# A change to a kernel

A Trainium2 kernel in raw Bass for eight cores. Each change is traced through the code before it is run; then its result is given, and at the end why.

## The inputs

From the reference program:

~~~python
kernel_name = 'mk_xattn_ffn_d2_seqx_r8_8f30dc'
~~~

The reference program's inputs, by name, type and shape, before any split over the cores:

~~~text
x: float32 [8, 128, 512]
ctx_4096: float32 [8, 128, 512]
mask_Bx1x4096_ff1: float32 [8, 1, 512]
mask_1x1xSxS2_ff0: float32 [1, 1, 128, 128]
L0_xattn_Wq: float32 [64, 128]
L0_xattn_bq: float32 [64]
L0_xattn_Wk: float32 [64, 128]
L0_xattn_bk: float32 [64]
L0_xattn_Wv: float32 [64, 128]
L0_xattn_bv: float32 [64]
L0_xattn_Wo: float32 [128, 64]
L0_xattn_bo: float32 [128]
L0_ffn_w_gate: float32 [1376, 512]
L0_ffn_w_up: float32 [1376, 512]
L0_ffn_w_down: float32 [512, 1376]
L1_xattn_Wq: float32 [4096, 512]
L1_xattn_Wk: float32 [1024, 512]
L1_xattn_Wv: float32 [1024, 512]
L1_xattn_Wo: float32 [512, 4096]
L1_xattn_q_norm_w: float32 [128]
L1_xattn_k_norm_w: float32 [128]
L1_ffn_w12: float32 [1024, 512]
L1_ffn_b12: float32 [1024]
L1_ffn_w3: float32 [512, 512]
L1_ffn_b3: float32 [512]
~~~

## The kernel

This version passes the check below. Parts that the changes do not touch are left out, as marked.

~~~python
from contextlib import ExitStack
import concourse.bass as bass
from concourse import mybir
F32 = mybir.dt.float32
FR = mybir.dt.float32r
ACT = mybir.ActivationFunctionType
ALU = mybir.AluOpType
AX_X = mybir.AxisListType.X
CORES = 8
P = 128
D = 512
KC = D // P
EPS = 1e-5
H0, DH0 = 8, 8
E0 = H0 * DH0
STACK = 32
NPATCH = D // P
MASKED = -1e30
KVH, GROUP, HD = 8, 4, 128
INTER = 1376
NBLK = -(-INTER // D)
LASTW = INTER - (NBLK - 1) * D
STREAM = (["k0", "k1", "v0", "g0", "u0", "g1", "u1", "d0", "g2", "u2", "d1", "d2", "v1", "q0", "q1"]
          + [n for g in range(2, KVH) for n in ([f"q{g}"] + [f"o{g - 3}"] * (g > 2))]
          + [f"o{g}" for g in range(KVH - 3, KVH)] + ["G", "U", "D"])
AT = {name: i for i, name in enumerate(STREAM)}
WHOLE = ("k0", "k1", "v0", "v1")
WIDTH = {"g2": LASTW, "u2": LASTW}
PARTS = {"d2": -(-LASTW // P)}
STAGES, SPLITS = 10, 4
SPLIT = [n for n in STREAM if n not in WHOLE]
SPLIT_AT = {name: i for i, name in enumerate(SPLIT)}
def units():
    out = []
    for name in SPLIT:
        n = PARTS.get(name, KC)
        out += [(name, 0, 2), (name, 2, n)]
    return out
UNITS = units()
def done_count(name, part=None):
    return max([i + 1 for i, (n, a, b) in enumerate(UNITS)
                if n == name and (part is None or a <= part < b)], default=0)
def used(name):
    return AT[name] + 1
def turned_parts(n):
    return n + 1 + (n >= NBLK - 1)
DOWN = ["d0", "d1", "d2"]
GATE = ["g0", "g1", "g2"]
UP = ["u0", "u1", "u2"]
HALF = D // 2
BIAS_STEPS = (3, 4, 5)
STEPS = KVH + 3
AHEAD = (1, 1, 1, 2, 2, 2, 2, 1, 2, 2, 0)
def share(n, i, of):
    return n * (i + 1) // of - n * i // of
def wait(eng, sem, value):
    if value > 0:
        eng.wait_ge(sem, value)
def build(nc, A, out):
    with ExitStack() as ctx:
        def alloc(stack):
            return lambda name, shape, dt=F32: stack.enter_context(nc.sbuf_tensor(name, shape, dt))
        ps = ctx.enter_context(nc.psum_tensor("ps", [P, 8, 512], F32))
        g_ = alloc(ctx)
        with nc.sbuf_tensor("stage", [P, STAGES, KC, D], F32) as stage:
            pass
        w_lo = g_("w_lo", [P, STAGES, KC, D], FR)
        w_hi = g_("w_hi", [P, SPLITS, KC, D], FR)
        x = g_("x", [P, D])
        xn = g_("xn", [P, D])
        hT_hi = g_("hT_hi", [P, KC, P], FR)
        hT_lo = g_("hT_lo", [P, KC, P], FR)
        ctxT = g_("ctxT", [P, KC, P])
        ident = g_("ident", [P, P])
        neghalf = g_("neghalf", [P, KVH])
# ... lines 76 to 122 left out
        with ExitStack() as l1:
# ... lines 124 to 127 left out
            bias_lo = a_("bias_lo", [1, 3 * D], FR)
            silu = a_("silu", [P, 2, D])
            gated = a_("gated", [P, 2, D])
            gT_hi = a_("gT_hi", [P, 2, KC, P], FR)
            gT_lo = a_("gT_lo", [P, 2, KC, P], FR)
            q_sq = a_("q_sq", [P, GROUP, HD])
            q_norm = a_("q_norm", [P, 2, GROUP, HD])
            qT = a_("qT", [P, 2, GROUP, P])
# ... lines 136 to 140 left out
            den = a_("den", [P, 2, GROUP])
            rden = a_("rden", [P, 2, GROUP])
            pT = a_("pT", [P, 2, GROUP, P])
            oT_hi = a_("oT_hi", [P, 2, GROUP, P], FR)
            oT_lo = a_("oT_lo", [P, 2, GROUP, P], FR)
        names = """x_in early_in ctxT_in ctx_in mask_in late_in att_in out_written
            ident_zero ident_ready const_ready
            hi_ready lo_ready chunk_used
            ln_step ln_rstd xn_ready ln_turned hT_hi_ready hT_lo_ready
            col_ready wst_hi_ready wst_lo_ready factor_ready maskb_ready xh_ready xl_ready
            stack_done neghi_ready stack_ready v0_done v0_ready vaug_ready
            s0_done max0_ready sub0_ready exp0_ready t0_done t0_ready t0_last_ready pv0_done rden0_ready o0_ready
            oT0_done gelu_ready gelhi_ready gello_ready wo0_hi_ready wo0_lo_ready wo0_done delta0_ready x_ready
            k_copied v_copied ksq_ready ksum_ready kvar_ready krstd_ready knorm_ready kT_done kT_copied
            half_done silu_ready gated_ready g_turned gT_hi_ready gT_lo_ready
            sq_ready qsum_ready qvar_ready rq_ready qnorm_ready q_turned qT_ready
            s_done masked_ready negmax_ready exp_ready rden_ready pn_ready p_turned pT_ready
            pv_done oT_hi_ready oT_lo_ready
            bias_hi_ready bias_lo_ready""".split()
        S = {n: ctx.enter_context(nc.semaphore(n)) for n in names}
        w_in = [ctx.enter_context(nc.semaphore(f"w_in{i}")) for i in range(STAGES)]
        STACKS = ((1, 6), (0, 7), (2, 5), (3, 4))
        T0_BANK = 4
        KV_BANK, PV0_BANK, WO0_BANK, OT0_BANK = 6, 7, 4, 5
        LN_BANK, GT_BANK, DOWN_BANK = 5, 6, 7
        KT_BANKS = 4, 5
        G1T_BANKS = 6, 4
        QT_BANK, S_BANK, PT_BANK, OT_BANK, WO_BANK = 2, 3, 4, 5, 6
        scores0 = ps[:, 0:4, :].rearrange("p a (s n) -> p a s n", s=4)
        pv0 = ps[:, PV0_BANK, 0:4 * H0 * (DH0 + 1)].rearrange("p (a h e) -> p a h e", a=NPATCH, h=H0)
        def heads(bank, n=GROUP):
            return ps[:, bank].rearrange("p (h d) -> p h d", h=n)
        def slot_of(name):
            return AT[name] % STAGES
        def chunk_in(eng, name):
            eng.wait_ge(w_in[slot_of(name)], 16 * (AT[name] // STAGES + 1))
        def low_maker(eng, V):
            todo = iter(UNITS)
            def lo(n):
                for _ in range(n):
                    name, a, b = next(todo)
                    eng.wait_ge(S["hi_ready"], done_count(name, b - 1))
                    at, s, w = slot_of(name), SPLIT_AT[name] % SPLITS, WIDTH.get(name, D)
                    V.tensor_tensor(w_lo[:, at, a:b, :w], stage[:, at, a:b, :w], w_hi[:, s, a:b, :w].bitcast(F32),
                                    ALU.subtract).then_inc(S["lo_ready"], 1)
            return lo
        block = ctx.enter_context(nc.Block())
        @block.sync
        def _(sp):
            sp.dma_start(x[:], A["x"]).then_inc(S["x_in"], 16)
            for dst, src in ((wst_in[:], A["wst"]), (stack_col[:, 0:6], A["stack_col"]),
                             (mask_sel_in[:], A["mask_sel"]), (mask_row[:], A["mask"])):
                sp.dma_start(dst, src).then_inc(S["early_in"], 16)
            sp.dma_start(ctxT[:], A["ctxT"]).then_inc(S["ctxT_in"], 16)
            def chunk_load(c):
                name = STREAM[c]
                if c >= STAGES:
                    sp.wait_ge(S["chunk_used"], c - STAGES + 1)
                n, w = PARTS.get(name, KC), WIDTH.get(name, D)
                sp.dma_start(stage[:, slot_of(name), 0:n, :w], A["weights"][c, :, 0:n, :w])\
                  .then_inc(w_in[slot_of(name)], 16)
            chunk_load(0)
            sp.dma_start(ctx_nat[:], A["ctx"]).then_inc(S["ctx_in"], 16)
            for dst, src in ((wv0[:], A["wv0"]), (bv0[:], A["bv0"].partition_broadcast(P)), (wo0_in[:], A["wo0"]),
                             (bo0[:], A["bo0"]), (norm_w[:, 0:2], A["norm_w"]),
                             (mask_b[:], A["mask"].rearrange("a s -> (a s)").partition_broadcast(P))):
                sp.dma_start(dst, src).then_inc(S["late_in"], 16)
            for c in range(1, STAGES):
                chunk_load(c)
            for c in range(STAGES, len(STREAM)):
                if STREAM[c] == "q0":
                    sp.wait_ge(S["x_ready"], 1)
                    sp.dma_start(mask1[:], A["mask1"]).then_inc(S["att_in"], 16)
                    sp.dma_start(bias_in[:], A["bias"]).then_inc(S["att_in"], 16)
                chunk_load(c)
            sp.wait_ge(S["x_ready"], 4)
            sp.dma_start(out, x[:]).then_inc(S["out_written"], 16)
            sp.wait_ge(S["out_written"], 16)
        @block.gpsimd
        def _(pool):
            V = nc.gpsimd
            V.memset(neghalf[:], -0.5).then_inc(S["const_ready"], 1)
            V.memset(ident[:], 0.0).then_inc(S["ident_zero"], 1)
            V.memset(ones[:], 1.0).then_inc(S["const_ready"], 1)
            V.memset(v_aug[:], 1.0).then_inc(S["vaug_ready"], 1)
            pool.wait_ge(S["ident_zero"], 1)
            V.affine_select(out=ident[:], in_=ident[:], compare_op=ALU.not_equal, fill=1.0, base=0,
                            pattern=[[-1, P]], channel_multiplier=1).then_inc(S["ident_ready"], 1)
            def ln_power(i):
                pool.wait_ge(S["ln_step"], 3 * i + 3)
                V.tensor_tensor(rstd[:], vareps[:], neghalf[:, 0:1], ALU.pow).then_inc(S["ln_rstd"], 1)
            pool.wait_ge(S["const_ready"], 2)
            ln_power(0)
            pool.wait_ge(S["wo0_hi_ready"], 1)
            V.tensor_tensor(wo0_lo[:], wo0_in[:], wo0_hi[:].bitcast(F32), ALU.subtract).then_inc(S["wo0_lo_ready"], 1)
            ln_power(1)
            pool.wait_ge(S["k_copied"], 2)
            V.tensor_tensor(k_norm[:], k_raw[:], k_raw[:], ALU.mult).then_inc(S["ksq_ready"], 1)
            pool.wait_ge(S["kvar_ready"], 1)
            V.tensor_tensor(krstd[:], kvar[:], neghalf[:], ALU.pow).then_inc(S["krstd_ready"], 1)
            pool.wait_ge(S["krstd_ready"], 1)
            V.tensor_tensor(k_norm[:], k_raw[:], krstd[:].unsqueeze(2).broadcast_to([P, KVH, HD]), ALU.mult)\
             .then_inc(S["knorm_ready"], 1)
            ln_power(2)
            for s in range(STEPS):
                if s < KVH:
                    pool.wait_ge(S["qvar_ready"], s + 1)
                    V.tensor_tensor(rq[:], qvar[:], neghalf[:, 0:GROUP], ALU.pow).then_inc(S["rq_ready"], 1)
                if 1 <= s <= KVH:
                    g = s - 1
                    pool.wait_ge(S["rden_ready"], g + 1)
                    V.tensor_tensor(prob[:, g % 2], prob[:, g % 2],
                                    rden[:, g % 2].unsqueeze(2).broadcast_to([P, GROUP, P]), ALU.mult)\
                     .then_inc(S["pn_ready"], 1)
                if s in BIAS_STEPS:
                    i = BIAS_STEPS.index(s)
                    cols = slice(i * D, (i + 1) * D)
                    pool.wait_ge(S["bias_hi_ready"], i + 1)
                    V.tensor_tensor(bias_lo[:, cols], bias_in[:, cols], bias_hi[:, cols].bitcast(F32), ALU.subtract)\
                     .then_inc(S["bias_lo_ready"], 1)
            ln_power(3)
        @block.scalar
        def _(act):
            def copy(o, i):
                return nc.scalar.activation(o, i, ACT.Copy)
            todo = iter(UNITS)
            def hi(n):
                for _ in range(n):
                    name, a, b = next(todo)
                    chunk_in(act, name)
                    if SPLIT_AT[name] >= SPLITS:
                        act.wait_ge(S["chunk_used"], AT[SPLIT[SPLIT_AT[name] - SPLITS]] + 1)
                    s, w = SPLIT_AT[name] % SPLITS, WIDTH.get(name, D)
                    copy(w_hi[:, s, a:b, :w], stage[:, slot_of(name), a:b, :w]).then_inc(S["hi_ready"], 1)
            act.wait_ge(S["early_in"], 16 * 4)
            copy(wst_hi[:], wst_in[:]).then_inc(S["wst_hi_ready"], 1)
            copy(mask_sel[:], mask_sel_in[:]).then_inc(S["wst_hi_ready"], 1)
            act.wait_ge(S["xn_ready"], 1)
            copy(xn0_hi[:], xn[:]).then_inc(S["xh_ready"], 1)
            act.wait_ge(S["col_ready"], 1)
# ... lines 281 to 284 left out
            def kv_copy(i):
                act.wait_ge(S["chunk_used"], used(WHOLE[i]))
                dst = (k_raw, v)[i // 2][:, 4 * (i % 2):4 * (i % 2) + 4]
                copy(dst, heads(KV_BANK)).then_inc(S[("k_copied", "v_copied")[i // 2]], 1)
            def exp0(u):
                q, half = divmod(u, 2)
                act.wait_ge(S["sub0_ready"], u + 1)
                w = work0[:, q, 2 * half:2 * half + 2]
                nc.scalar.activation(w, w, ACT.Exp, scale=float(DH0) ** -0.5).then_inc(S["exp0_ready"], 1)
            def evac_t0(u):
                q, half = divmod(u, 2)
                for j in range(2):
                    act.wait_ge(S["t0_done"], 2 * u + j + 1)
                    wait(act, S["pv0_done"], 4 * (q - 1) + 2 * half + j + 1)
                    copy(pT0[:, 2 * half + j], heads(T0_BANK + j)).then_inc(S["t0_ready"], 1)
            act.wait_ge(S["late_in"], 16 * 6)
            copy(wo0_hi[:], wo0_in[:]).then_inc(S["wo0_hi_ready"], 1)
            exp0(0)
            hi(1)
            evac_t0(0)
            exp0(1)
            hi(1)
            exp0(2)
            evac_t0(1)
            kv_copy(0)
            hi(1)
            exp0(3)
            evac_t0(2)
            hi(3)
            act.wait_ge(S["oT0_done"], 1)
            nc.scalar.activation(gel[:], ps[:, OT0_BANK, 0:2 * P].rearrange("p (s n) -> p s n", s=2), ACT.Gelu)\
              .then_inc(S["gelu_ready"], 1)
            act.wait_ge(S["gelu_ready"], 1)
            copy(gel_hi[:], gel[:]).then_inc(S["gelhi_ready"], 1)
            kv_copy(1)
            hi(2)
            def ln_high(i):
                act.wait_ge(S["ln_turned"], i)
                copy(hT_hi[:], heads(LN_BANK)).then_inc(S["hT_hi_ready"], 1)
            def gate(n, bank, w=D):
                act.wait_ge(S["chunk_used"], used(GATE[n]))
                wait(act, S["gated_ready"], n - 1)
                nc.scalar.activation(silu[:, n % 2, :w], ps[:, bank, :w], ACT.Silu).then_inc(S["silu_ready"], 1)
            def gated_high(n, parts=KC, rows=P):
                act.wait_ge(S["g_turned"], n + 1)
                if n >= 2:
                    act.wait_ge(S["chunk_used"], used(DOWN[n - 2]))
                m = parts if rows == P else parts - 1
                last = copy(gT_hi[:, n % 2, 0:m], heads(GT_BANK)[:, 0:m])
                if rows < P:
                    last.then_inc(S["gT_hi_ready"], 1)
                    last = copy(gT_hi[:rows, n % 2, m], heads(GT_BANK)[:rows, m])
                last.then_inc(S["gT_hi_ready"], 1)
            ln_high(1)
            kv_copy(2)
            gate(0, 0)
            hi(2)
            gated_high(0)
            gate(1, 2)
            hi(6)
            gate(2, 0, LASTW)
            gated_high(1)
            hi(2)
            gated_high(2, PARTS["d2"], LASTW % P)
            for n in range(2):
                act.wait_ge(S["kT_done"], n + 1)
                nc.scalar.activation(kT[:, 4 * n:4 * n + 4], heads(KT_BANKS[n]), ACT.Copy, scale=norm_w[:, 2:3])\
                  .then_inc(S["kT_copied"], 1)
            hi(4)
            ln_high(2)
            kv_copy(3)
            hi(2)
            for s in range(STEPS):
                n = 2 * AHEAD[s]
                if 1 <= s <= KVH:
                    g = s - 1
                    act.wait_ge(S["q_turned"], g + 1)
                    wait(act, S["s_done"], g - 1)
                    copy(qT[:, g % 2], heads(QT_BANK)).then_inc(S["qT_ready"], 1)
                if s <= KVH:
                    hi(share(n, 0, 4))
                if s < KVH:
                    act.wait_ge(S["chunk_used"], used(f"q{s}"))
                    wait(act, S["qsum_ready"], s)
                    nc.scalar.activation(q_sq[:], heads(s % 2), ACT.Square).then_inc(S["sq_ready"], 1)
                if s <= KVH:
                    hi(share(n, 1, 4))
                if s in BIAS_STEPS:
                    i = BIAS_STEPS.index(s)
                    cols = slice(i * D, (i + 1) * D)
                    act.wait_ge(S["att_in"], 32)
                    copy(bias_hi[:, cols], bias_in[:, cols]).then_inc(S["bias_hi_ready"], 1)
                    if s == BIAS_STEPS[-1]:
# ... lines 378 to 384 left out
                if 2 <= s <= KVH + 1:
                    g = s - 2
                    act.wait_ge(S["pv_done"], g + 1)
                    if g >= 2:
                        act.wait_ge(S["chunk_used"], used(f"o{g - 2}"))
                    copy(oT_hi[:, g % 2], heads(OT_BANK)).then_inc(S["oT_hi_ready"], 1)
                hi(share(n, 2, 4) + share(n, 3, 4) if s <= KVH else n)
            ln_high(3)
            for j in range(2):
                act.wait_ge(*((S["half_done"], 1) if j == 0 else (S["chunk_used"], used("G"))))
                nc.scalar.activation(silu[:, j, :HALF], ps[:, j, :HALF], ACT.Silu).then_inc(S["silu_ready"], 1)
                act.wait_ge(S["g_turned"], NBLK + j + 1)
                copy(gT_hi[:, 0, 2 * j:2 * j + 2], heads(G1T_BANKS[j])[:, 0:2]).then_inc(S["gT_hi_ready"], 1)
        @block.vector
        def _(dve):
            V = nc.vector
            lo = low_maker(dve, V)
            def layer_norm(i, between=lambda: None):
                wait(dve, S["x_ready"], i)
                V.bn_stats(stats[:], x[:]).then_inc(S["ln_step"], 1)
                dve.wait_ge(S["ln_step"], 3 * i + 1)
                V.bn_aggr(meanvar[:], stats[:]).then_inc(S["ln_step"], 1)
                dve.wait_ge(S["ln_step"], 3 * i + 2)
                V.tensor_scalar(vareps[:], meanvar[:, 1:2], EPS, None, ALU.add).then_inc(S["ln_step"], 1)
                between()
                dve.wait_ge(S["ln_rstd"], i + 1)
                V.tensor_scalar(xn[:], x[:], meanvar[:, 0:1], rstd[:], ALU.subtract, ALU.mult).then_inc(S["xn_ready"], 1)
            def ln_low(i):
                dve.wait_ge(S["hT_hi_ready"], i)
                V.tensor_tensor(hT_lo[:], heads(LN_BANK), hT_hi[:].bitcast(F32), ALU.subtract)\
                 .then_inc(S["hT_lo_ready"], 1)
            dve.wait_ge(S["x_in"], 16)
            def early():
                dve.wait_ge(S["early_in"], 16 * 4)
# ... lines 419 to 435 left out
            def soft0(u):
                q, half = divmod(u, 2)
                s = ps[:, 2 * half:2 * half + 2].rearrange("p a (s n) -> p (a s) n", n=P)
                dve.wait_ge(S["s0_done"], u + 1)
                V.tensor_reduce(smax0[:, u], s, AX_X, ALU.max).then_inc(S["max0_ready"], 1)
                dve.wait_ge(S["max0_ready"], u + 1)
                V.tensor_tensor(work0[:, q, 2 * half:2 * half + 2].rearrange("p a s n -> p (a s) n"), s,
                                smax0[:, u].unsqueeze(2).broadcast_to([P, 8, P]), ALU.subtract)\
                 .then_inc(S["sub0_ready"], 1)
            def evac_t0(u):
                q, half = divmod(u, 2)
                for j in range(2):
                    dve.wait_ge(S["t0_done"], 2 * u + j + 1)
                    wait(dve, S["pv0_done"], 4 * (q - 1) + 2 * half + j + 1)
                    V.tensor_copy(pT0[:, 2 * half + j], heads(T0_BANK + j)).then_inc(S["t0_last_ready"], 1)
            def out0():
                dve.wait_ge(S["pv0_done"], 8)
                V.reciprocal(rden0[:].unsqueeze(3), pv0[:, :, :, DH0:DH0 + 1]).then_inc(S["rden0_ready"], 1)
                dve.wait_ge(S["rden0_ready"], 1)
                V.tensor_tensor(o_tile[:].rearrange("p s (h e) -> p s h e", e=DH0), pv0[:, :, :, 0:DH0],
                                rden0[:].unsqueeze(3).broadcast_to([P, NPATCH, H0, DH0]), ALU.mult)\
                 .then_inc(S["o0_ready"], 1)
# ... lines 458 to 465 left out
            soft0(1)
            soft0(2)
            soft0(3)
            lo(4)
            evac_t0(3)
            out0()
            V.tensor_scalar(norm_w[:, 2:3], norm_w[:, 0:1], norm_w[:, 1:2], float(HD) ** -0.5,
                            ALU.mult, ALU.mult).then_inc(S["factor_ready"], 1)
            lo(2)
            dve.wait_ge(S["gelhi_ready"], 1)
            V.tensor_tensor(gel_lo[:], gel[:], gel_hi[:].bitcast(F32), ALU.subtract).then_inc(S["gello_ready"], 1)
            dve.wait_ge(S["wo0_done"], 1)
            V.scalar_tensor_tensor(mask_b[:], ps[:, WO0_BANK], bo0[:], mask_b[:], ALU.add, ALU.mult)\
# ... lines 479 to 481 left out
            def gate_up(n, bank, w=D):
                dve.wait_ge(S["silu_ready"], n + 1)
                dve.wait_ge(S["chunk_used"], used(UP[n]))
                wait(dve, S["g_turned"], n - 1)
                V.tensor_tensor(gated[:, n % 2, :w], ps[:, bank, :w], silu[:, n % 2, :w], ALU.mult)\
                 .then_inc(S["gated_ready"], 1)
            def gated_low(n, parts=KC, rows=P):
                dve.wait_ge(S["gT_hi_ready"], turned_parts(n))
                m = parts if rows == P else parts - 1
                last = V.tensor_tensor(gT_lo[:, n % 2, 0:m], heads(GT_BANK)[:, 0:m],
                                       gT_hi[:, n % 2, 0:m].bitcast(F32), ALU.subtract)
                if rows < P:
                    last.then_inc(S["gT_lo_ready"], 1)
                    last = V.tensor_tensor(gT_lo[:rows, n % 2, m], heads(GT_BANK)[:rows, m],
                                           gT_hi[:rows, n % 2, m].bitcast(F32), ALU.subtract)
                last.then_inc(S["gT_lo_ready"], 1)
            def add_to_x(bank, last):
                dve.wait_ge(S["chunk_used"], used(last))
                V.tensor_tensor(x[:], x[:], ps[:, bank], ALU.add).then_inc(S["x_ready"], 1)
            layer_norm(1)
            lo(2)
            ln_low(1)
            gate_up(0, 1)
            lo(2)
            gated_low(0)
            dve.wait_ge(S["ksq_ready"], 1)
            V.tensor_reduce(ksum[:], k_norm[:], AX_X, ALU.add).then_inc(S["ksum_ready"], 1)
            dve.wait_ge(S["ksum_ready"], 1)
            V.tensor_scalar(kvar[:], ksum[:], 1.0 / HD, EPS, ALU.mult, ALU.add).then_inc(S["kvar_ready"], 1)
            gate_up(1, 3)
            lo(4)
            gated_low(1)
            lo(2)
            gate_up(2, 1, LASTW)
            gated_low(2, PARTS["d2"], LASTW % P)
            lo(4)
            add_to_x(DOWN_BANK, "d2")
            layer_norm(2)
            ln_low(2)
            lo(4)
            dve.wait_ge(S["att_in"], 32)
            for s in range(STEPS):
                n = 2 * AHEAD[s]
                if 2 <= s <= KVH + 1:
                    g = s - 2
                    dve.wait_ge(S["p_turned"], g + 1)
                    wait(dve, S["pv_done"], g - 1)
                    V.tensor_copy(pT[:, g % 2], heads(PT_BANK)).then_inc(S["pT_ready"], 1)
                if s < KVH:
                    lo(share(n, 0, 4))
                    dve.wait_ge(S["sq_ready"], s + 1)
                    V.tensor_reduce(qsum[:], q_sq[:], AX_X, ALU.add).then_inc(S["qsum_ready"], 1)
                    dve.wait_ge(S["qsum_ready"], s + 1)
                    wait(dve, S["rq_ready"], s)
                    V.tensor_scalar(qvar[:], qsum[:], 1.0 / HD, EPS, ALU.mult, ALU.add).then_inc(S["qvar_ready"], 1)
                if 1 <= s <= KVH:
# ... lines 538 to 545 left out
                if s < KVH:
                    dve.wait_ge(S["rq_ready"], s + 1)
                    wait(dve, S["q_turned"], s - 1)
                    V.tensor_tensor(q_norm[:, s % 2], heads(s % 2), rq[:].unsqueeze(2).broadcast_to([P, GROUP, HD]),
                                    ALU.mult).then_inc(S["qnorm_ready"], 1)
                if s <= KVH:
                    lo(share(n, 1, 4) + (share(n, 0, 4) if s == KVH else 0))
                if 1 <= s <= KVH:
                    dve.wait_ge(S["exp_ready"], g + 1)
                    V.reciprocal(rden[:, g % 2], den[:, g % 2]).then_inc(S["rden_ready"], 1)
                if 2 <= s <= KVH + 1:
                    g = s - 2
                    dve.wait_ge(S["oT_hi_ready"], g + 1)
                    if g >= 2:
                        dve.wait_ge(S["chunk_used"], used(f"o{g - 2}"))
                    V.tensor_tensor(oT_lo[:, g % 2], heads(OT_BANK), oT_hi[:, g % 2].bitcast(F32), ALU.subtract)\
                     .then_inc(S["oT_lo_ready"], 1)
                lo(share(n, 2, 4) + share(n, 3, 4) if s <= KVH else n)
            add_to_x(WO_BANK, f"o{KVH - 1}")
            layer_norm(3)
            ln_low(3)
            for j in range(2):
                dve.wait_ge(S["silu_ready"], NBLK + j + 1)
                dve.wait_ge(*((S["half_done"], 2) if j == 0 else (S["chunk_used"], used("U"))))
                V.tensor_tensor(gated[:, j, :HALF], ps[:, 2 + j, :HALF], silu[:, j, :HALF], ALU.mult)\
                 .then_inc(S["gated_ready"], 1)
                dve.wait_ge(S["gT_hi_ready"], turned_parts(NBLK - 1) + j + 1)
                V.tensor_tensor(gT_lo[:, 0, 2 * j:2 * j + 2], heads(G1T_BANKS[j])[:, 0:2],
                                gT_hi[:, 0, 2 * j:2 * j + 2].bitcast(F32), ALU.subtract).then_inc(S["gT_lo_ready"], 1)
            add_to_x(DOWN_BANK, "D")
        @block.tensor
        def _(pe):
            T = nc.tensor
            def three(o, s_hi, s_lo, m_hi, m_lo, start, stop):
                T.matmul(o, s_hi, m_hi, start=start, stop=False)
                T.matmul(o, s_hi, m_lo, start=False, stop=False)
                return T.matmul(o, s_lo, m_hi, start=False, stop=stop)
            def part(name, p, o, s_hi, s_lo, start, stop, cols=None):
                pe.wait_ge(S["hi_ready"], done_count(name, p))
                pe.wait_ge(S["lo_ready"], done_count(name, p))
                at, s, w, rows = slot_of(name), SPLIT_AT[name] % SPLITS, WIDTH.get(name, D), s_hi.shape[0]
                cols = cols or slice(0, w)
                last = three(o, s_hi, s_lo, w_hi[:rows, s, p, cols], w_lo[:rows, at, p, cols], start, stop)
                if p == PARTS.get(name, KC) - 1 and cols.stop == w:
                    last.then_inc(S["chunk_used"], 1)
                return last
            def kv(name, p):
# ... lines 593 to 603 left out
            def turn(bank, src, n=KC, w=P):
                for k in range(n):
                    last = T.transpose(heads(bank)[:, k], src(k), ident[:])
                return last
# ... lines 608 to 691 left out
            def ln_turn(i):
                pe.wait_ge(S["xn_ready"], i + 1)
                turn(LN_BANK, lambda k: xn[:, k * P:(k + 1) * P]).then_inc(S["ln_turned"], 1)
            def ln_wait(i):
                pe.wait_ge(S["hT_lo_ready"], i)
            def project(name, bank, parts=range(KC), start=True):
                w = WIDTH.get(name, D)
                for k in parts:
                    part(name, k, ps[:, bank, :w], hT_hi[:, k], hT_lo[:, k], start and k == 0, k == KC - 1)
            def turn_gated(n, w=D):
                pe.wait_ge(S["gated_ready"], n + 1)
                if n:
                    pe.wait_ge(S["gT_lo_ready"], turned_parts(n - 1))
                for k in range(-(-w // P)):
                    cols = min(P, w - k * P)
                    last = T.transpose(heads(GT_BANK)[:cols, k], gated[:, n % 2, k * P:k * P + cols], ident[:])
                last.then_inc(S["g_turned"], 1)
            def down(n, start, stop, w=D):
                pe.wait_ge(S["gT_lo_ready"], turned_parts(n))
                parts = -(-w // P)
                for k in range(parts):
                    rows = min(P, w - k * P)
                    part(DOWN[n], k, ps[:, DOWN_BANK], gT_hi[:rows, n % 2, k], gT_lo[:rows, n % 2, k],
                         start and k == 0, stop and k == parts - 1)
            ln_turn(1)
            kv("v0", 3)
# ... lines 718 to 740 left out
            for s in range(STEPS):
                def output(parts):
                    for h in parts:
                        part(f"o{s - 3}", h, ps[:, WO_BANK], oT_hi[:, (s - 3) % 2, h], oT_lo[:, (s - 3) % 2, h],
                             s == 3 and h == 0, s == STEPS - 1 and h == GROUP - 1)
                if s < KVH:
                    project(f"q{s}", s % 2, range(KC if s == 1 else 2))
# ... lines 748 to 765 left out
                        T.matmul(o, ones_r[:], bias_hi[:, cols], start=True, stop=False)
                        T.matmul(o, ones_r[:], bias_lo[:, cols], start=False, stop=False)
                if s >= 3:
                    pe.wait_ge(S["oT_lo_ready"], s - 2)
                if s > KVH:
                    output(range(2))
                if 1 <= s <= KVH:
# ... lines 773 to 780 left out
                if 2 <= s <= KVH + 1:
                    g = s - 2
                    if g == 0:
                        pe.wait_ge(S["v_copied"], 2)
                    pe.wait_ge(S["pT_ready"], g + 1)
                    wait(pe, S["oT_lo_ready"], g)
                    T.matmul(ps[:, OT_BANK], v[:, g], pT[:, g % 2].rearrange("p h n -> p (h n)"), start=True, stop=True)\
                     .then_inc(S["pv_done"], 1)
                if s >= 3:
                    output(range(2, GROUP))
            ln_turn(3)
            ln_wait(3)
            def half_project(name, bank, j):
                for k in range(KC):
                    last = part(name, k, ps[:, bank, :HALF], hT_hi[:, k], hT_lo[:, k], False, k == KC - 1,
                                slice(j * HALF, (j + 1) * HALF))
                if j == 0:
                    last.then_inc(S["half_done"], 1)
            def half_turn(j):
                pe.wait_ge(S["gated_ready"], NBLK + j + 1)
                for k in range(2):
                    last = T.transpose(heads(G1T_BANKS[j])[:, k], gated[:, j, k * P:(k + 1) * P], ident[:])
                last.then_inc(S["g_turned"], 1)
            def half_down(j):
                pe.wait_ge(S["gT_lo_ready"], turned_parts(NBLK - 1) + j + 1)
                for k in range(2 * j, 2 * j + 2):
                    part("D", k, ps[:, DOWN_BANK], gT_hi[:, 0, k], gT_lo[:, 0, k], False, k == KC - 1)
            half_project("G", 0, 0)
            half_project("U", 2, 0)
            half_project("G", 1, 1)
# ... lines 811 to 815 left out
def kernel(**inputs):
# ... lines 817 to 844 left out
    def put(name, w, row, col):
        block = w.T[row:row + D, col:col + D]
        for k in range(-(-block.shape[0] // P)):
            b = block[k * P:(k + 1) * P]
            weights[AT[name], :b.shape[0], k, :b.shape[1]] = b
# ... lines 850 to 887 left out
    A = {n[3:]: nc.dram_tensor(n, v.shape, mybir.dt.from_np(v.dtype), kind="ExternalInput").ap()
         for n, v in feeds[0].items()}
    out = nc.dram_tensor("out_0", (P, D), F32, kind="ExternalOutput").ap()
# ... lines 891 to 894 left out
~~~

## The check

Each version is built for the chip and then run in the instruction-level simulator with its race detector on. The run must end, and the outputs must be finite and agree with the reference within bounds. A version can fail by a data race, a semaphore race, a deadlock, NaN or inf, wrong values, a read of memory that it has not written, or a refusal by the build. The simulator fills memory that was never written with NaN and refuses most reads of bytes that still belong to an earlier tile.

## Change 1, to the kernel above

~~~diff
--- before.py
+++ after.py
@@ -27,19 +27,7 @@
 WHOLE = ("k0", "k1", "v0", "v1")
 WIDTH = {"g2": LASTW, "u2": LASTW}
 PARTS = {"d2": -(-LASTW // P)}
-STAGES, SPLITS = 10, 4
-SPLIT = [n for n in STREAM if n not in WHOLE]
-SPLIT_AT = {name: i for i, name in enumerate(SPLIT)}
-def units():
-    out = []
-    for name in SPLIT:
-        n = PARTS.get(name, KC)
-        out += [(name, 0, 2), (name, 2, n)]
-    return out
-UNITS = units()
-def done_count(name, part=None):
-    return max([i + 1 for i, (n, a, b) in enumerate(UNITS)
-                if n == name and (part is None or a <= part < b)], default=0)
+STAGES = 13
 def used(name):
     return AT[name] + 1
 def turned_parts(n):
@@ -50,9 +38,6 @@
 HALF = D // 2
 BIAS_STEPS = (3, 4, 5)
 STEPS = KVH + 3
-AHEAD = (1, 1, 1, 2, 2, 2, 2, 1, 2, 2, 0)
-def share(n, i, of):
-    return n * (i + 1) // of - n * i // of
 def wait(eng, sem, value):
     if value > 0:
         eng.wait_ge(sem, value)
@@ -62,14 +47,10 @@
             return lambda name, shape, dt=F32: stack.enter_context(nc.sbuf_tensor(name, shape, dt))
         ps = ctx.enter_context(nc.psum_tensor("ps", [P, 8, 512], F32))
         g_ = alloc(ctx)
-        with nc.sbuf_tensor("stage", [P, STAGES, KC, D], F32) as stage:
-            pass
-        w_lo = g_("w_lo", [P, STAGES, KC, D], FR)
-        w_hi = g_("w_hi", [P, SPLITS, KC, D], FR)
+        stage = g_("stage", [P, STAGES, KC, D])
         x = g_("x", [P, D])
         xn = g_("xn", [P, D])
-        hT_hi = g_("hT_hi", [P, KC, P], FR)
-        hT_lo = g_("hT_lo", [P, KC, P], FR)
+        hT = g_("hT", [P, KC, P])
         ctxT = g_("ctxT", [P, KC, P])
         ident = g_("ident", [P, P])
         neghalf = g_("neghalf", [P, KVH])
@@ -128,8 +109,7 @@
             bias_lo = a_("bias_lo", [1, 3 * D], FR)
             silu = a_("silu", [P, 2, D])
             gated = a_("gated", [P, 2, D])
-            gT_hi = a_("gT_hi", [P, 2, KC, P], FR)
-            gT_lo = a_("gT_lo", [P, 2, KC, P], FR)
+            gT = a_("gT", [P, 2, KC, P])
             q_sq = a_("q_sq", [P, GROUP, HD])
             q_norm = a_("q_norm", [P, 2, GROUP, HD])
             qT = a_("qT", [P, 2, GROUP, P])
@@ -141,21 +121,20 @@
             den = a_("den", [P, 2, GROUP])
             rden = a_("rden", [P, 2, GROUP])
             pT = a_("pT", [P, 2, GROUP, P])
-            oT_hi = a_("oT_hi", [P, 2, GROUP, P], FR)
-            oT_lo = a_("oT_lo", [P, 2, GROUP, P], FR)
+            oT = a_("oT", [P, 2, GROUP, P])
         names = """x_in early_in ctxT_in ctx_in mask_in late_in att_in out_written
             ident_zero ident_ready const_ready
-            hi_ready lo_ready chunk_used
-            ln_step ln_rstd xn_ready ln_turned hT_hi_ready hT_lo_ready
+            chunk_used
+            ln_step ln_rstd xn_ready ln_turned hT_ready
             col_ready wst_hi_ready wst_lo_ready factor_ready maskb_ready xh_ready xl_ready
             stack_done neghi_ready stack_ready v0_done v0_ready vaug_ready
             s0_done max0_ready sub0_ready exp0_ready t0_done t0_ready t0_last_ready pv0_done rden0_ready o0_ready
             oT0_done gelu_ready gelhi_ready gello_ready wo0_hi_ready wo0_lo_ready wo0_done delta0_ready x_ready
             k_copied v_copied ksq_ready ksum_ready kvar_ready krstd_ready knorm_ready kT_done kT_copied
-            half_done silu_ready gated_ready g_turned gT_hi_ready gT_lo_ready
+            half_done silu_ready gated_ready g_turned gT_ready
             sq_ready qsum_ready qvar_ready rq_ready qnorm_ready q_turned qT_ready
             s_done masked_ready negmax_ready exp_ready rden_ready pn_ready p_turned pT_ready
-            pv_done oT_hi_ready oT_lo_ready
+            pv_done oT_ready
             bias_hi_ready bias_lo_ready""".split()
         S = {n: ctx.enter_context(nc.semaphore(n)) for n in names}
         w_in = [ctx.enter_context(nc.semaphore(f"w_in{i}")) for i in range(STAGES)]
@@ -174,16 +153,6 @@
             return AT[name] % STAGES
         def chunk_in(eng, name):
             eng.wait_ge(w_in[slot_of(name)], 16 * (AT[name] // STAGES + 1))
-        def low_maker(eng, V):
-            todo = iter(UNITS)
-            def lo(n):
-                for _ in range(n):
-                    name, a, b = next(todo)
-                    eng.wait_ge(S["hi_ready"], done_count(name, b - 1))
-                    at, s, w = slot_of(name), SPLIT_AT[name] % SPLITS, WIDTH.get(name, D)
-                    V.tensor_tensor(w_lo[:, at, a:b, :w], stage[:, at, a:b, :w], w_hi[:, s, a:b, :w].bitcast(F32),
-                                    ALU.subtract).then_inc(S["lo_ready"], 1)
-            return lo
         block = ctx.enter_context(nc.Block())
         @block.sync
         def _(sp):
@@ -263,15 +232,6 @@
         def _(act):
             def copy(o, i):
                 return nc.scalar.activation(o, i, ACT.Copy)
-            todo = iter(UNITS)
-            def hi(n):
-                for _ in range(n):
-                    name, a, b = next(todo)
-                    chunk_in(act, name)
-                    if SPLIT_AT[name] >= SPLITS:
-                        act.wait_ge(S["chunk_used"], AT[SPLIT[SPLIT_AT[name] - SPLITS]] + 1)
-                    s, w = SPLIT_AT[name] % SPLITS, WIDTH.get(name, D)
-                    copy(w_hi[:, s, a:b, :w], stage[:, slot_of(name), a:b, :w]).then_inc(S["hi_ready"], 1)
             act.wait_ge(S["early_in"], 16 * 4)
             copy(wst_hi[:], wst_in[:]).then_inc(S["wst_hi_ready"], 1)
             copy(mask_sel[:], mask_sel_in[:]).then_inc(S["wst_hi_ready"], 1)
@@ -300,75 +260,60 @@
             act.wait_ge(S["late_in"], 16 * 6)
             copy(wo0_hi[:], wo0_in[:]).then_inc(S["wo0_hi_ready"], 1)
             exp0(0)
-            hi(1)
             evac_t0(0)
             exp0(1)
-            hi(1)
             exp0(2)
             evac_t0(1)
             kv_copy(0)
-            hi(1)
             exp0(3)
             evac_t0(2)
-            hi(3)
             act.wait_ge(S["oT0_done"], 1)
             nc.scalar.activation(gel[:], ps[:, OT0_BANK, 0:2 * P].rearrange("p (s n) -> p s n", s=2), ACT.Gelu)\
               .then_inc(S["gelu_ready"], 1)
             act.wait_ge(S["gelu_ready"], 1)
             copy(gel_hi[:], gel[:]).then_inc(S["gelhi_ready"], 1)
             kv_copy(1)
-            hi(2)
-            def ln_high(i):
+            def ln_evac(i):
                 act.wait_ge(S["ln_turned"], i)
-                copy(hT_hi[:], heads(LN_BANK)).then_inc(S["hT_hi_ready"], 1)
+                copy(hT[:], heads(LN_BANK)).then_inc(S["hT_ready"], 1)
             def gate(n, bank, w=D):
                 act.wait_ge(S["chunk_used"], used(GATE[n]))
                 wait(act, S["gated_ready"], n - 1)
                 nc.scalar.activation(silu[:, n % 2, :w], ps[:, bank, :w], ACT.Silu).then_inc(S["silu_ready"], 1)
-            def gated_high(n, parts=KC, rows=P):
+            def gated_evac(n, parts=KC, rows=P):
                 act.wait_ge(S["g_turned"], n + 1)
                 if n >= 2:
                     act.wait_ge(S["chunk_used"], used(DOWN[n - 2]))
                 m = parts if rows == P else parts - 1
-                last = copy(gT_hi[:, n % 2, 0:m], heads(GT_BANK)[:, 0:m])
+                last = copy(gT[:, n % 2, 0:m], heads(GT_BANK)[:, 0:m])
                 if rows < P:
-                    last.then_inc(S["gT_hi_ready"], 1)
-                    last = copy(gT_hi[:rows, n % 2, m], heads(GT_BANK)[:rows, m])
-                last.then_inc(S["gT_hi_ready"], 1)
-            ln_high(1)
+                    last.then_inc(S["gT_ready"], 1)
+                    last = copy(gT[:rows, n % 2, m], heads(GT_BANK)[:rows, m])
+                last.then_inc(S["gT_ready"], 1)
+            ln_evac(1)
             kv_copy(2)
             gate(0, 0)
-            hi(2)
-            gated_high(0)
+            gated_evac(0)
             gate(1, 2)
-            hi(6)
             gate(2, 0, LASTW)
-            gated_high(1)
-            hi(2)
-            gated_high(2, PARTS["d2"], LASTW % P)
+            gated_evac(1)
+            gated_evac(2, PARTS["d2"], LASTW % P)
             for n in range(2):
                 act.wait_ge(S["kT_done"], n + 1)
                 nc.scalar.activation(kT[:, 4 * n:4 * n + 4], heads(KT_BANKS[n]), ACT.Copy, scale=norm_w[:, 2:3])\
                   .then_inc(S["kT_copied"], 1)
-            hi(4)
-            ln_high(2)
+            ln_evac(2)
             kv_copy(3)
-            hi(2)
             for s in range(STEPS):
-                n = 2 * AHEAD[s]
                 if 1 <= s <= KVH:
                     g = s - 1
                     act.wait_ge(S["q_turned"], g + 1)
                     wait(act, S["s_done"], g - 1)
                     copy(qT[:, g % 2], heads(QT_BANK)).then_inc(S["qT_ready"], 1)
-                if s <= KVH:
-                    hi(share(n, 0, 4))
                 if s < KVH:
                     act.wait_ge(S["chunk_used"], used(f"q{s}"))
                     wait(act, S["qsum_ready"], s)
                     nc.scalar.activation(q_sq[:], heads(s % 2), ACT.Square).then_inc(S["sq_ready"], 1)
-                if s <= KVH:
-                    hi(share(n, 1, 4))
                 if s in BIAS_STEPS:
                     i = BIAS_STEPS.index(s)
                     cols = slice(i * D, (i + 1) * D)
@@ -387,18 +332,16 @@
                     act.wait_ge(S["pv_done"], g + 1)
                     if g >= 2:
                         act.wait_ge(S["chunk_used"], used(f"o{g - 2}"))
-                    copy(oT_hi[:, g % 2], heads(OT_BANK)).then_inc(S["oT_hi_ready"], 1)
-                hi(share(n, 2, 4) + share(n, 3, 4) if s <= KVH else n)
-            ln_high(3)
+                    copy(oT[:, g % 2], heads(OT_BANK)).then_inc(S["oT_ready"], 1)
+            ln_evac(3)
             for j in range(2):
                 act.wait_ge(*((S["half_done"], 1) if j == 0 else (S["chunk_used"], used("G"))))
                 nc.scalar.activation(silu[:, j, :HALF], ps[:, j, :HALF], ACT.Silu).then_inc(S["silu_ready"], 1)
                 act.wait_ge(S["g_turned"], NBLK + j + 1)
-                copy(gT_hi[:, 0, 2 * j:2 * j + 2], heads(G1T_BANKS[j])[:, 0:2]).then_inc(S["gT_hi_ready"], 1)
+                copy(gT[:, 0, 2 * j:2 * j + 2], heads(G1T_BANKS[j])[:, 0:2]).then_inc(S["gT_ready"], 1)
         @block.vector
         def _(dve):
             V = nc.vector
-            lo = low_maker(dve, V)
             def layer_norm(i, between=lambda: None):
                 wait(dve, S["x_ready"], i)
                 V.bn_stats(stats[:], x[:]).then_inc(S["ln_step"], 1)
@@ -409,10 +352,6 @@
                 between()
                 dve.wait_ge(S["ln_rstd"], i + 1)
                 V.tensor_scalar(xn[:], x[:], meanvar[:, 0:1], rstd[:], ALU.subtract, ALU.mult).then_inc(S["xn_ready"], 1)
-            def ln_low(i):
-                dve.wait_ge(S["hT_hi_ready"], i)
-                V.tensor_tensor(hT_lo[:], heads(LN_BANK), hT_hi[:].bitcast(F32), ALU.subtract)\
-                 .then_inc(S["hT_lo_ready"], 1)
             dve.wait_ge(S["x_in"], 16)
             def early():
                 dve.wait_ge(S["early_in"], 16 * 4)
@@ -466,12 +405,10 @@
             soft0(1)
             soft0(2)
             soft0(3)
-            lo(4)
             evac_t0(3)
             out0()
             V.tensor_scalar(norm_w[:, 2:3], norm_w[:, 0:1], norm_w[:, 1:2], float(HD) ** -0.5,
                             ALU.mult, ALU.mult).then_inc(S["factor_ready"], 1)
-            lo(2)
             dve.wait_ge(S["gelhi_ready"], 1)
             V.tensor_tensor(gel_lo[:], gel[:], gel_hi[:].bitcast(F32), ALU.subtract).then_inc(S["gello_ready"], 1)
             dve.wait_ge(S["wo0_done"], 1)
@@ -485,50 +422,27 @@
                 wait(dve, S["g_turned"], n - 1)
                 V.tensor_tensor(gated[:, n % 2, :w], ps[:, bank, :w], silu[:, n % 2, :w], ALU.mult)\
                  .then_inc(S["gated_ready"], 1)
-            def gated_low(n, parts=KC, rows=P):
-                dve.wait_ge(S["gT_hi_ready"], turned_parts(n))
-                m = parts if rows == P else parts - 1
-                last = V.tensor_tensor(gT_lo[:, n % 2, 0:m], heads(GT_BANK)[:, 0:m],
-                                       gT_hi[:, n % 2, 0:m].bitcast(F32), ALU.subtract)
-                if rows < P:
-                    last.then_inc(S["gT_lo_ready"], 1)
-                    last = V.tensor_tensor(gT_lo[:rows, n % 2, m], heads(GT_BANK)[:rows, m],
-                                           gT_hi[:rows, n % 2, m].bitcast(F32), ALU.subtract)
-                last.then_inc(S["gT_lo_ready"], 1)
             def add_to_x(bank, last):
                 dve.wait_ge(S["chunk_used"], used(last))
                 V.tensor_tensor(x[:], x[:], ps[:, bank], ALU.add).then_inc(S["x_ready"], 1)
             layer_norm(1)
-            lo(2)
-            ln_low(1)
             gate_up(0, 1)
-            lo(2)
-            gated_low(0)
             dve.wait_ge(S["ksq_ready"], 1)
             V.tensor_reduce(ksum[:], k_norm[:], AX_X, ALU.add).then_inc(S["ksum_ready"], 1)
             dve.wait_ge(S["ksum_ready"], 1)
             V.tensor_scalar(kvar[:], ksum[:], 1.0 / HD, EPS, ALU.mult, ALU.add).then_inc(S["kvar_ready"], 1)
             gate_up(1, 3)
-            lo(4)
-            gated_low(1)
-            lo(2)
             gate_up(2, 1, LASTW)
-            gated_low(2, PARTS["d2"], LASTW % P)
-            lo(4)
             add_to_x(DOWN_BANK, "d2")
             layer_norm(2)
-            ln_low(2)
-            lo(4)
             dve.wait_ge(S["att_in"], 32)
             for s in range(STEPS):
-                n = 2 * AHEAD[s]
                 if 2 <= s <= KVH + 1:
                     g = s - 2
                     dve.wait_ge(S["p_turned"], g + 1)
                     wait(dve, S["pv_done"], g - 1)
                     V.tensor_copy(pT[:, g % 2], heads(PT_BANK)).then_inc(S["pT_ready"], 1)
                 if s < KVH:
-                    lo(share(n, 0, 4))
                     dve.wait_ge(S["sq_ready"], s + 1)
                     V.tensor_reduce(qsum[:], q_sq[:], AX_X, ALU.add).then_inc(S["qsum_ready"], 1)
                     dve.wait_ge(S["qsum_ready"], s + 1)
@@ -548,30 +462,16 @@
                     wait(dve, S["q_turned"], s - 1)
                     V.tensor_tensor(q_norm[:, s % 2], heads(s % 2), rq[:].unsqueeze(2).broadcast_to([P, GROUP, HD]),
                                     ALU.mult).then_inc(S["qnorm_ready"], 1)
-                if s <= KVH:
-                    lo(share(n, 1, 4) + (share(n, 0, 4) if s == KVH else 0))
                 if 1 <= s <= KVH:
                     dve.wait_ge(S["exp_ready"], g + 1)
                     V.reciprocal(rden[:, g % 2], den[:, g % 2]).then_inc(S["rden_ready"], 1)
-                if 2 <= s <= KVH + 1:
-                    g = s - 2
-                    dve.wait_ge(S["oT_hi_ready"], g + 1)
-                    if g >= 2:
-                        dve.wait_ge(S["chunk_used"], used(f"o{g - 2}"))
-                    V.tensor_tensor(oT_lo[:, g % 2], heads(OT_BANK), oT_hi[:, g % 2].bitcast(F32), ALU.subtract)\
-                     .then_inc(S["oT_lo_ready"], 1)
-                lo(share(n, 2, 4) + share(n, 3, 4) if s <= KVH else n)
             add_to_x(WO_BANK, f"o{KVH - 1}")
             layer_norm(3)
-            ln_low(3)
             for j in range(2):
                 dve.wait_ge(S["silu_ready"], NBLK + j + 1)
                 dve.wait_ge(*((S["half_done"], 2) if j == 0 else (S["chunk_used"], used("U"))))
                 V.tensor_tensor(gated[:, j, :HALF], ps[:, 2 + j, :HALF], silu[:, j, :HALF], ALU.mult)\
                  .then_inc(S["gated_ready"], 1)
-                dve.wait_ge(S["gT_hi_ready"], turned_parts(NBLK - 1) + j + 1)
-                V.tensor_tensor(gT_lo[:, 0, 2 * j:2 * j + 2], heads(G1T_BANKS[j])[:, 0:2],
-                                gT_hi[:, 0, 2 * j:2 * j + 2].bitcast(F32), ALU.subtract).then_inc(S["gT_lo_ready"], 1)
             add_to_x(DOWN_BANK, "D")
         @block.tensor
         def _(pe):
@@ -580,12 +480,11 @@
                 T.matmul(o, s_hi, m_hi, start=start, stop=False)
                 T.matmul(o, s_hi, m_lo, start=False, stop=False)
                 return T.matmul(o, s_lo, m_hi, start=False, stop=stop)
-            def part(name, p, o, s_hi, s_lo, start, stop, cols=None):
-                pe.wait_ge(S["hi_ready"], done_count(name, p))
-                pe.wait_ge(S["lo_ready"], done_count(name, p))
-                at, s, w, rows = slot_of(name), SPLIT_AT[name] % SPLITS, WIDTH.get(name, D), s_hi.shape[0]
+            def part(name, p, o, src, start, stop, cols=None):
+                chunk_in(pe, name)
+                w, rows = WIDTH.get(name, D), src.shape[0]
                 cols = cols or slice(0, w)
-                last = three(o, s_hi, s_lo, w_hi[:rows, s, p, cols], w_lo[:rows, at, p, cols], start, stop)
+                last = T.matmul(o, src, stage[:rows, slot_of(name), p, cols], start=start, stop=stop)
                 if p == PARTS.get(name, KC) - 1 and cols.stop == w:
                     last.then_inc(S["chunk_used"], 1)
                 return last
@@ -693,25 +592,25 @@
                 pe.wait_ge(S["xn_ready"], i + 1)
                 turn(LN_BANK, lambda k: xn[:, k * P:(k + 1) * P]).then_inc(S["ln_turned"], 1)
             def ln_wait(i):
-                pe.wait_ge(S["hT_lo_ready"], i)
+                pe.wait_ge(S["hT_ready"], i)
             def project(name, bank, parts=range(KC), start=True):
                 w = WIDTH.get(name, D)
                 for k in parts:
-                    part(name, k, ps[:, bank, :w], hT_hi[:, k], hT_lo[:, k], start and k == 0, k == KC - 1)
+                    part(name, k, ps[:, bank, :w], hT[:, k], start and k == 0, k == KC - 1)
             def turn_gated(n, w=D):
                 pe.wait_ge(S["gated_ready"], n + 1)
                 if n:
-                    pe.wait_ge(S["gT_lo_ready"], turned_parts(n - 1))
+                    pe.wait_ge(S["gT_ready"], turned_parts(n - 1))
                 for k in range(-(-w // P)):
                     cols = min(P, w - k * P)
                     last = T.transpose(heads(GT_BANK)[:cols, k], gated[:, n % 2, k * P:k * P + cols], ident[:])
                 last.then_inc(S["g_turned"], 1)
             def down(n, start, stop, w=D):
-                pe.wait_ge(S["gT_lo_ready"], turned_parts(n))
+                pe.wait_ge(S["gT_ready"], turned_parts(n))
                 parts = -(-w // P)
                 for k in range(parts):
                     rows = min(P, w - k * P)
-                    part(DOWN[n], k, ps[:, DOWN_BANK], gT_hi[:rows, n % 2, k], gT_lo[:rows, n % 2, k],
+                    part(DOWN[n], k, ps[:, DOWN_BANK], gT[:rows, n % 2, k],
                          start and k == 0, stop and k == parts - 1)
             ln_turn(1)
             kv("v0", 3)
@@ -741,7 +640,7 @@
             for s in range(STEPS):
                 def output(parts):
                     for h in parts:
-                        part(f"o{s - 3}", h, ps[:, WO_BANK], oT_hi[:, (s - 3) % 2, h], oT_lo[:, (s - 3) % 2, h],
+                        part(f"o{s - 3}", h, ps[:, WO_BANK], oT[:, (s - 3) % 2, h],
                              s == 3 and h == 0, s == STEPS - 1 and h == GROUP - 1)
                 if s < KVH:
                     project(f"q{s}", s % 2, range(KC if s == 1 else 2))
@@ -766,7 +665,7 @@
                         T.matmul(o, ones_r[:], bias_hi[:, cols], start=True, stop=False)
                         T.matmul(o, ones_r[:], bias_lo[:, cols], start=False, stop=False)
                 if s >= 3:
-                    pe.wait_ge(S["oT_lo_ready"], s - 2)
+                    pe.wait_ge(S["oT_ready"], s - 2)
                 if s > KVH:
                     output(range(2))
                 if 1 <= s <= KVH:
@@ -783,7 +682,7 @@
                     if g == 0:
                         pe.wait_ge(S["v_copied"], 2)
                     pe.wait_ge(S["pT_ready"], g + 1)
-                    wait(pe, S["oT_lo_ready"], g)
+                    wait(pe, S["oT_ready"], g)
                     T.matmul(ps[:, OT_BANK], v[:, g], pT[:, g % 2].rearrange("p h n -> p (h n)"), start=True, stop=True)\
                      .then_inc(S["pv_done"], 1)
                 if s >= 3:
@@ -792,7 +691,7 @@
             ln_wait(3)
             def half_project(name, bank, j):
                 for k in range(KC):
-                    last = part(name, k, ps[:, bank, :HALF], hT_hi[:, k], hT_lo[:, k], False, k == KC - 1,
+                    last = part(name, k, ps[:, bank, :HALF], hT[:, k], False, k == KC - 1,
                                 slice(j * HALF, (j + 1) * HALF))
                 if j == 0:
                     last.then_inc(S["half_done"], 1)
@@ -802,9 +701,9 @@
                     last = T.transpose(heads(G1T_BANKS[j])[:, k], gated[:, j, k * P:(k + 1) * P], ident[:])
                 last.then_inc(S["g_turned"], 1)
             def half_down(j):
-                pe.wait_ge(S["gT_lo_ready"], turned_parts(NBLK - 1) + j + 1)
+                pe.wait_ge(S["gT_ready"], turned_parts(NBLK - 1) + j + 1)
                 for k in range(2 * j, 2 * j + 2):
-                    part("D", k, ps[:, DOWN_BANK], gT_hi[:, 0, k], gT_lo[:, 0, k], False, k == KC - 1)
+                    part("D", k, ps[:, DOWN_BANK], gT[:, 0, k], False, k == KC - 1)
             half_project("G", 0, 0)
             half_project("U", 2, 0)
             half_project("G", 1, 1)
~~~

### Trace

1. The diff, in order.
- Constants: `STAGES` 10 to 13; `SPLITS`, `UNITS`, `done_count`, `AHEAD`, `share` are removed.
- Buffers: `stage` becomes its own F32 tensor instead of sharing bytes with `w_lo`; `w_lo` and `w_hi` go; `hT`, `gT`, `oT` replace the hi/lo pairs.
- Semaphores: `hi_ready`, `lo_ready` go; `hT_ready`, `gT_ready`, `oT_ready` replace pairs; `w_in` has 13 entries.
- Scalar: every `hi(n)` goes; copies write F32 `hT` (bank 5), `gT` (banks 6, 4), `oT` (bank 5).
- Vector: every `lo(n)`, `ln_low`, `gated_low` and the `oT_lo` subtract go.
- Tensor: `part` waits `chunk_in` and issues one F32 matmul from `stage`; the other waits are renamed.

2. Space and operands. A slot is 4 × 512 × 4 = 8192 bytes per partition. Before: 10 + 4 slots, 114688 bytes; after: 13, 106496. The pairs halve too, so the total shrinks. `T.matmul(o, src, stage[:rows, ...])` has both operands F32 in SBUF, at most 512 columns, one bank. For the last part of `d2`, `LASTW` = 352, so rows = 96 on both operands. `three` survives for the callers not shown. Closed.

3. Does the ring still match the stream? k0..v1 occupy 0 to 12 and `q0` is 13, the first trip of `range(STAGES, len(STREAM))`, so the `STREAM[c] == "q0"` branch that loads `mask1` and `bias_in` still runs. With 11 it would also run; with 14 it would be skipped. At c = 13 slot 0 is refilled after `chunk_used` ≥ 1, that is k0. STREAM has 15 + 6 + 5 + 3 + 3 = 32 entries: 15 fixed, q2..q7 (6), o0..o4 (5), o5..o7, G, U, D. The last, D at 31, goes to slot 5 after `chunk_used` ≥ 19. The reader waits 16 × (31 // 13 + 1) = 48 on `w_in[5]`, which receives loads 5, 18, 31. Each reload follows full use of the former chunk, whose own reader waited for its load, so increments cannot mix. The Trainium skill's page on TensorE says matmuls finish in program order, so the increment on the last part covers the earlier ones.

4. Is `mask1` now loaded too early? SP formerly passed loads 10 to 12, hence `chunk_used` ≥ 3, before `x_ready` ≥ 1. Now only `x_ready` ≥ 1 remains. The layer-0 buffers whose bytes may be reused feed the delta that produces this first increment: gel, wo0, `mask_b` and the softmax chain. Their allocation lines are partly left out, but no printed layer-0 read follows `x_ready` 1. k_raw is written by `kv_copy(0)` already in layer 0, so it cannot be treated as late data. No printed conflict.

5. Lost transitive orders on Vector, layer 0. `lo(4)` before `evac_t0(3)` carried an order after Scalar's `late_in` wait, and `norm_w`, `bo0`, `mask_b` are read later. Does it survive? `evac_t0(3)` waits `t0_done` ≥ 7; those transposes need `exp0`, which Scalar issues after `act.wait_ge(S["late_in"], 16 * 6)`; `pv0_done` ≥ 8 also follows. The turning lines are partly left out, but data dependence on `exp0_ready` supplies the order.

6. `hT` overwrites. `ln_evac(2)` waits `ln_turned` 2; that transposes `xn` made after `add_to_x(DOWN_BANK, "d2")`, hence after `chunk_used` 12, which follows every g and u matmul. `ln_evac(3)` follows o7's use likewise. Readers wait `hT_ready` ≥ i. Closed.

7. `gT` counts: `turned_parts` gives 1, 2, 4 for n = 0, 1, 2; Scalar increments 1, 1, 2. `turn_gated(1)` waits 1 and `turn_gated(2)` waits 2 before rewriting bank 6; `gated_evac(2)` waits d0 used before rewriting gT half 0. The final halves reach 5 and 6, which `half_down` awaits. Vector no longer reads bank 6, so one reader's semaphore suffices.

8. `gated` and `silu`: `gate_up(n)` still waits `g_turned` n - 1, `gate(n)` still waits `gated_ready` n - 1. u2 into bank 1 follows d0 in the stream, and `turn_gated(0)` before d0 waited `gated_ready` 1, so Vector has read bank 1.

9. `oT`: Scalar at g waits o{g-2} used; Tensor waits `oT_ready` ≥ g before rewriting bank 5, and at s = 3, 10 waits 1, 8. `ln_turn(3)` on bank 5 follows the wait for 8. Output into bank 6 at s = 3 follows `v_copied` 2 at s = 2. `half_turn(0)` on bank 6 needs `gated` written after Vector's add from bank 6.

10. Bank 5 between `kT` and `ln_turn(2)`. Scalar reads `heads(KT_BANKS[1])`, bank 5, and `ln_turn` prints only `pe.wait_ge(S["xn_ready"], i + 1)`. Formerly Vector's `lo` counts were 4+2+2+2+4+2 = 16, then `lo(4)` reached unit 20, part of q0, whose `hi` came after the `kT` copies; thus `xn_ready` 3 implied that bank 5 was read. That order is gone. Is there a `kT_copied` wait ahead of `ln_turn(2)`? Those tensor lines are left out. The Trainium skill's PSUM page makes two engines on one bank × quadrant an error, so a race follows if no explicit wait stands there. The printed lines do not show its absence; `kT_copied` is counted for some waiter, and the scores need it at s = 1 in any case. It stays open as a risk.

11. Deadlock: Scalar still runs `gate(2)` before `gated_evac(1)`, needing `chunk_used` g2, which in the stream precedes d1 and needs only `hT`. Vector only loses waits. Every new wait has its increment: `hT_ready` 3, `gT_ready` 6, `oT_ready` 8. `chunk_in` by Tensor for 13 resident chunks needs no use beforehand. No cycle.

12. Values: full F32 products replace three rounded ones, with the start and stop flags of each group's ends kept; G, U and D still use start False onto earlier contents, whose bias seeding uses matmuls. Precision does not fall.

13. Weighing: the riskiest access is `ln_turn(2)` into bank 5, whose possible lost order would give a race; it hangs on an unseen line. The riskiest new printed access, Tensor's read of `stage`, is closed by `chunk_in(pe, name)` and `chunk_used`. Everything printed is consistent, so the forecast is a pass.

Verdict before the run: it passes the check (chance of passing: 69 in 100).

### Result

The version passed the check. It also gave the right result on a Trainium2 chip.

## Why change 1 passed

A near version deadlocked:

~~~text
DeadlockException: Deadlock detected!
simulate(): machine quiescent with 50 timeline(s) still parked — deadlock:
  core 0 I-110: parked on SemWait { wait: SyncWait { sync_type: semaphore, id: 111, ant_name: Some("chunk_used"), wait_mode: sem_ge_imm, wait_value: Some(16), wait_reg: None }, receive_overhead_ns: 0 }
  core 0 I-144: parked on SemWait { wait: SyncWait { sync_type: semaphore, id: 165, ant_name: Some("qvar_ready"), wait_mode: sem_ge_imm, wait_value: Some(1), wait_reg: None }, receive_overhead_ns: 35 }
[cut]
~~~

From that version to this one:

~~~diff
--- before.py
+++ after.py
@@ -28,5 +28,5 @@
 WIDTH = {"g2": LASTW, "u2": LASTW}
 PARTS = {"d2": -(-LASTW // P)}
-STAGES = 14
+STAGES = 13
 def used(name):
     return AT[name] + 1
@@ -39,7 +39,4 @@
 BIAS_STEPS = (3, 4, 5)
 STEPS = KVH + 3
-AHEAD = (1, 1, 1, 2, 2, 2, 2, 1, 2, 2, 0)
-def share(n, i, of):
-    return n * (i + 1) // of - n * i // of
 def wait(eng, sem, value):
     if value > 0:
~~~

The place where it could most easily break is the tie between ring depth and the side loads. `mask1` and `bias_in` are loaded only inside `if STREAM[c] == "q0":`, in the loop `for c in range(STAGES, len(STREAM))`. In `STREAM`, `q0` has index 13. With `STAGES = 13` the loop begins at 13, so its first trip waits `x_ready` ≥ 1, issues both loads and brings `att_in` to 32.

The near version has `STAGES = 14`. There `q0` is loaded by `for c in range(1, STAGES)`, the branch never runs, and `att_in` stays 0. Vector stops at `dve.wait_ge(S["att_in"], 32)`, ahead of the loop that writes `qvar`. Pool then parks on `qvar_ready` ≥ 1, which is I-144. The `chunk_used` ≥ 16 wait of I-110 is likely Sync's: c = 29, the chunk `G`, needs 29 - 14 + 1 = 16, the use of `q2`. Scalar also waits for 16 at s = 2, but without `qvar` it cannot get past `q_turned` at s = 1. The cut message names no engine.

The removed `AHEAD` and `share` have no printed use left, so `STAGES` is the difference. The rule comes from the code; the message confirms it.

The trace in hindsight. The forecast was right. Step 3 decided it: `q0` is 13, the branch still runs at 13, and "with 14 it would be skipped", which the near version's run bears out.

Step 11 is false in "needs only `hT`": `used("g2")` is 9, and that count includes d0, which waits `gT_ready` ≥ 1. `gated_evac(0)`, issued earlier on Scalar, supplies it, so its finding stands.

Step 10's recount holds: `lo` reaches 16, then 20, and units 19 and 20 are `q0`, whose `hi` followed 18 units and the `kT` copies. Its open doubt, bank 5 before `ln_turn(2)`, is settled for the simulator by the pass; the ordering line is left out. The chip's right result fits. Step 7's "Vector no longer reads bank 6" is true only of the turned gate parts: `add_to_x(WO_BANK, ...)` still reads that bank, as step 9 itself says, so the finding stands. Steps 4, 5 and 10 rested partly on left-out lines.

To carry over. When a ring's depth changes, check that every side action keyed to a chunk's name inside the refill loop still falls at or beyond the loop's first index, and follow the semaphore it feeds to its waiters.
